# A change to a kernel

A Trainium2 kernel in raw Bass. Each change is traced through the code before it is run; then its result is given, and at the end why.

## The inputs

From the reference program:

~~~python
kernel_name = 'mk_adaln_ffn_d4_seqx_r4_2518c5'
~~~

The reference program's inputs, by name, type and shape:

~~~text
x: float32 [4, 512, 512]
fside_BxSxS_0: float32 [4, 512, 512]
cond_512: float32 [4, 128]
L0_cond_w: float32 [512]
L0_cond_u: float32 [512]
L0_ffn_w1: float32 [2048, 512]
L0_ffn_b1: float32 [2048]
L0_ffn_ln_g: float32 [2048]
L0_ffn_ln_b: float32 [2048]
L0_ffn_w2: float32 [512, 2048]
L0_ffn_b2: float32 [512]
L1_cond_w: float32 [512]
L1_cond_u: float32 [512]
L1_ffn_w_up: float32 [1024, 512]
L1_ffn_w_down: float32 [512, 1024]
L2_cond_w: float32 [512]
L2_cond_u: float32 [512]
L2_ffn_W_gate: float32 [8, 512]
L2_ffn_w_gate_proj: float32 [8, 512, 256]
L2_ffn_w_up_proj: float32 [8, 512, 256]
L2_ffn_w_down_proj: float32 [8, 256, 512]
L3_cond_w: float32 [512]
L3_cond_u: float32 [512]
L3_ffn_SU_ug: float32 [512]
L3_ffn_SU_dp: float32 [2048]
L3_ffn_Wscale_ug: float32 [4096]
L3_ffn_Wscale_dp: float32 [512]
L3_ffn_W_up: float32 [2048, 512]
L3_ffn_W_gate: float32 [2048, 512]
L3_ffn_W_down: float32 [512, 2048]
~~~

## The kernel

This version passes the check below. Parts that the changes do not touch are left out, as marked.

~~~python
from contextlib import ExitStack
import concourse.bass as bass
from concourse import mybir
F32 = mybir.dt.float32
F32R = mybir.dt.float32r
BF16 = mybir.dt.bfloat16
F16 = mybir.dt.float16
U32 = mybir.dt.uint32
ALU = mybir.AluOpType
ACT = mybir.ActivationFunctionType
AXIS = mybir.AxisListType
ds = bass.ds
P = 128
LAYERS = 4
BATCH, TIME, CH = 4, 512, 512
TOK = BATCH * TIME
CT = CH // P
TILES = TOK // P
TPB = TIME // P
UNITS = CT * BATCH
FF0, FF1, FF3 = 2048, 1024, 2048
EXPERTS, EXP_H = 8, 256
CHUNK = EXP_H
NCHUNK = 8
HT = CHUNK // P
GU = CT * CHUNK
DN = HT * CH
WCOLS = 2 * GU + DN
UP_PIECE = 8 * EXP_H
UP_AHEAD = CT * EXPERTS // 8
NB = 2 * TOK // P + EXPERTS - 1
WCOL = 2 * EXP_H
ROUTE_CONSTANTS = (("before", P), ("number", P), ("index", EXPERTS), ("lane", 1), ("token", TILES), ("of_expert", EXPERTS), ("block_of_expert", 1))
ROUTE_COLS = sum(width for _, width in ROUTE_CONSTANTS)
EPS = 1e-5
ROUND = 12582912.0
ROUND16 = 12582912.0 + 0x6600
OF_HALF = 1536.0
EXP_LN_TABLES = "natural_log_exp_and_others"
class Sem:
    def __init__(self, sem, step, start=0):
        self.sem, self.step, self.start, self.total = sem, step, start, start
    @property
    def inc(self):
        self.total += self.step
        return self.sem, self.step
    def at(self, i):
        return self.sem, self.start + (i + 1) * self.step
def due(j, lag, n, every=1):
    i, left = divmod(j - lag, every)
    return range(i, i + 1) if left == 0 and 0 <= i < n else ()
class Core:
    def __init__(self, nc, ctx):
        self.nc, self.ctx, self.events, self.free = nc, ctx, {}, []
    def event(self, name, step=1):
        if name not in self.events:
            if self.free:
                left = self.free.pop()
                self.events[name] = Sem(left.sem, step, left.total)
            else:
                self.events[name] = Sem(self.ctx.enter_context(self.nc.semaphore(name)), step)
# ... lines 62 to 69 left out
    def sb(self, scope, name, shape, dtype):
        return scope.enter_context(self.nc.sbuf_tensor(name, shape, dtype))
    def pair(self, scope, name, shape, dtype):
        return [self.sb(scope, f"{name}{s}", shape, dtype) for s in range(2)]
    def banks(self, scope, name, shape, dtype=F32):
        return scope.enter_context(self.nc.psum_tensor(name, shape, dtype))
# ... lines 76 to 79 left out
class Tables:
    def __init__(self, core, scope, c, d, bank):
        self.c, self.d, self.bank, self.events = c, d, bank, core.event
        sb = lambda n, k: core.sb(scope, n, [P, k], F32)
# ... lines 84 to 86 left out
        self.loaded, self.constants, self.tf_sum = core.event("tab_loaded", 16), core.event("tab_constants"), core.event("tab_cond_sum")
        self.tf_done, self.decay_done = core.event("tab_tf"), core.event("tab_decay")
        self.vec, self.done = core.event("tab_vector"), core.event("tab_done")
    def load(self, eng):
        for src, dst in ((self.d["cond"], self.cond), (self.d["w"], self.w_cols), (self.d["u"], self.c["u16"]),
                         (self.d["had"], self.h128), (self.d["ident"], self.c["ident"])):
            eng.dma_start(dst[:, :], src).then_inc(*self.loaded.inc)
    def cond_sum(self, eng):
        eng.wait_ge(*self.loaded.at(4))
        eng.wait_ge(*self.constants.at(0))
        eng.matmul(self.bank[:, 0:BATCH], self.c["ones"][:, :], self.cond[:, :], start=True, stop=True).then_inc(*self.tf_sum.inc)
    def functions(self, eng):
        eng.wait_ge(*self.constants.at(0))
# ... lines 100 to 105 left out
    def set_constants(self, eng):
# ... lines 107 to 114 left out
        eng.memset(c["ones"][:, :], 1.0).then_inc(*self.constants.inc)
    def of_units(self, eng):
        c = self.c
        eng.wait_ge(*self.loaded.at(4))
        eng.tensor_copy(c["H128"][:, :], self.h128[:, :])
# ... lines 120 to 144 left out
class WholeTransform:
    def __init__(self, core, scope, src, dst, h, bank, name):
        self.src, self.dst, self.h, self.bank = src, dst, h, bank
        self.a, self.out = (core.pair(scope, f"{name}_{n}", [P, CH], F32) for n in ("a", "out"))
# ... lines 149 to 159 left out
    def evacuate(self, eng, i, p):
# ... lines 161 to 163 left out
        eng.activation(self.out[p][:, :], self.bank[:, :], ACT.Copy).then_inc(*self.out_done.inc)
# ... lines 165 to 187 left out
class Wkv:
    def __init__(self, core, scope, c, d, out, layer, slots, gate=None, preloads=(), banks=(),
                 first=0, count=UNITS, tiles=None, added=()):
        self.preloads, self.layer, self.c, self.banks = preloads, layer, c, banks
        self.core, self.slots, self.gate, self.count = core, slots, gate, count
# ... lines 193 to 195 left out
        self.tag = f"wkv{layer}_{first}_"
# ... lines 197 to 203 left out
        buf = lambda n: tiles(n) if tiles else [core.sb(scope, f"wkv{layer}_{n}{p}", [P, TIME], F32) for p in range(slots)]
        self.k, self.ek, self.eu, self.ekv = buf("k"), buf("ek"), buf("eu"), buf("ekv")
        self.fd, self.bd, self.fn, self.bn = buf("fd"), buf("bd"), buf("fn"), buf("bn")
    def E(self, name):
        return self.e.setdefault(name, self.core.event(self.tag + name))
# ... lines 209 to 321 left out
    def den_on_tensor(self, eng, i, p):
        bank = self.banks[0]
# ... lines 324 to 326 left out
        if i >= 1:
            eng.wait_ge(*self.E("num_out" if len(self.banks) == 1 and "num" not in self.added else "den_out").at(i - 1))
        parts = (self.eu, self.fd) if "both" in self.added else (self.eu, self.fd, self.bd)
        for t, part in enumerate(parts):
            last = eng.matmul(bank[:, :], self.c["ident"][:, :], part[p][:, :], start=t == 0, stop=part is parts[-1])
        last.then_inc(*self.E("den").inc)
    def num_on_tensor(self, eng, i, p):
        bank = self.banks[-1]
        eng.wait_ge(*self.E("euv").at(i))
        eng.wait_ge(*self.E("scan_n").at(i))
        if len(self.banks) == 1:
# ... lines 338 to 340 left out
        for t, part in enumerate((self.k, self.fn, self.bn)):
            last = eng.matmul(bank[:, :], self.c["ident"][:, :], part[p][:, :], start=t == 0, stop=t == 2)
# ... lines 343 to 369 left out
        eng.tensor_tensor(fd, fd, self.bd[p][:, :], ALU.add).then_inc(*self.E("both").inc)
# ... lines 371 to 375 left out
    def recip(self, eng, i, p):
        self.recip_ln(eng, i, p)
        if self.banks:
# ... lines 379 to 383 left out
    def take_den(self, eng, i, p):
        fd = self.fd[p][:, :]
        eng.wait_ge(*self.done("den", i))
        eng.activation(fd, self.banks[0][:, :] if self.banks else fd, ACT.Relu, bias=self.c["minus_tiny"][:, :]).then_inc(*self.E("den_out").inc)
# ... lines 388 to 393 left out
        eng.activation(r0, fd, ACT.Ln, bias=self.c["tiny"][:, :]).then_inc(*self.E("ln").inc)
    def take_num(self, eng, i, p):
        eng.wait_ge(*self.E("num").at(i))
        eng.activation(self.fn[p][:, :], self.banks[-1][:, :], ACT.Copy).then_inc(*self.E("num_out").inc)
# ... lines 398 to 400 left out
        eng.activation(r0, r0, ACT.Exp, scale=-1.0).then_inc(*self.E("recip").inc)
# ... lines 402 to 404 left out
    def newton(self, eng, i, p):
# ... lines 406 to 409 left out
        eng.scalar_tensor_tensor(fd, fd, 2.0, r0, ALU.subtract, ALU.mult).then_inc(*self.E("newton").inc)
    def quotient(self, eng, i, p):
        fn, fd = self.fn[p][:, :], self.fd[p][:, :]
        eng.wait_ge(*self.E("newton").at(i))
        eng.wait_ge(*(self.E("num_out").at(i) if self.banks and "num" not in self.added else self.done("num", i)))
        eng.scalar_tensor_tensor(fn, fn, self.neg_gain[:, ds(i, 1)], fd, ALU.mult, ALU.mult).then_inc(*self.E("ratio").inc)
    def gated(self, eng, i, p):
        fn = self.fn[p][:, :]
        eng.wait_ge(*self.E("ratio").at(i))
        eng.tensor_tensor(fn, self.gate[:, ds(i * TIME, TIME)], fn, ALU.mult).then_inc(*self.E("gated").inc)
    def store(self, eng, i, p):
        eng.wait_ge(*self.E("ratio" if self.gate is None else "gated").at(i))
# ... lines 422 to 427 left out
def front(core, c, d, z_out, down_mid):
# ... lines 429 to 431 left out
    E = lambda n: e.setdefault(n, core.event(f"front_{n}"))
# ... lines 433 to 436 left out
    with ExitStack() as s:
        gate = core.sb(s, "gate", [P, CT * TOK], F32)
        sums_of_wkv = [core.banks(s, f"front_wkv{k}", [P, TIME]) for k in range(2)]
        w = Wkv(core, s, c, d, z_out, 0, SLOTS, gate, banks=sums_of_wkv)
        raw = core.pair(s, "front_abs", [P, PIECE], F32)
# ... lines 442 to 448 left out
        p_sum = core.banks(s, "front_psum", [P, 512])
        tables = Tables(core, s, c, d, p_sum)
        p_h = core.banks(s, "front_ph", [P, CH])
# ... lines 452 to 460 left out
        def _(eng):
# ... lines 462 to 488 left out
        def _(eng):
# ... lines 490 to 509 left out
        def _(eng):
            def gates(slabs):
                for k in slabs:
                    eng.wait_ge(*x_in.at(k))
                    eng.activation(gate[:, k * TOK:(k + 1) * TOK], c["x"][:, k, :], ACT.Sigmoid).then_inc(*gate_done.inc)
# ... lines 515 to 540 left out
        def _(eng):
# ... lines 542 to 585 left out
def layer0(core, c, d, z_in, wkv_out, tern):
    nc = core.nc
    e = {}
    def E(name):
        return e.setdefault(name, core.event(f"l0_{name}"))
# ... lines 591 to 594 left out
    with ExitStack() as s:
        pair = lambda n, w, dt=F32: core.pair(s, f"l0_{n}_", [P, w], dt)
        col = lambda n: core.pair(s, f"l0_{n}_", [P, 1], F32)
        z, qt1 = pair("z", CH), pair("qt1_", CH, BF16)
        qm1 = z
        a, n, qt2 = pair("a", FF0), pair("n", FF0), pair("qt2_", FF0, BF16)
        ident16, ident16_ready = core.sb(s, "l0_ident16", [P, P], F16), E("ident16")
        y = pair("y", CH)
        diag = [core.sb(s, "l0_diag", [P, P], F32)] * 2
# ... lines 604 to 609 left out
        p_z = p_t = core.banks(s, "l0_pz", [P, CH])
        p_a = core.banks(s, "l0_pa", [P, FF0])
        p_y = p_x = core.banks(s, "l0_py", [P, CH])
        w = Wkv(core, s, c, d, wkv_out, 1, 2, preloads=("recip",),
                banks=[core.banks(s, f"l0_wkv{k}", [P, TIME]) for k in range(2)])
# ... lines 615 to 619 left out
        def _(eng):
# ... lines 621 to 643 left out
        def _(eng):
            def rows_of_z(i, p):
# ... lines 646 to 648 left out
                for k in range(CT):
                    last = eng.transpose(p_z[:, k * P:(k + 1) * P], z[p][:, k * P:(k + 1) * P], c["ident"][:, :])
# ... lines 651 to 657 left out
            def bias(i, p):
                if i == 0:
                    eng.wait_ge(*bias_in.at(0))
                eng.wait_ge(*E("diag").at(i))
# ... lines 662 to 665 left out
                for m in range(FF0 // 512):
                    eng.matmul(p_a[:, m * 512:(m + 1) * 512], diag[p][:, :], rows["b1"][:, m * 512:(m + 1) * 512],
# ... lines 668 to 691 left out
            def cols_of_y(i, p):
                eng.wait_ge(*E("y").at(i))
                for k in range(CT):
                    last = eng.transpose(p_x[:, k * P:(k + 1) * P], y[p][:, k * P:(k + 1) * P], c["ident"][:, :])
# ... lines 696 to 716 left out
        def _(eng):
# ... lines 718 to 729 left out
            def diagonal(i, p):
# ... lines 731 to 733 left out
                eng.activation(diag[p][:, :], c["ident"][:, :], ACT.Identity, scale=rdq1[p][:, :]).then_inc(*E("diag").inc)
# ... lines 735 to 791 left out
        def _(eng):
# ... lines 793 to 811 left out
        def _(eng):
# ... lines 813 to 844 left out
            def inverse1(i, p):
                eng.wait_ge(*E("dq1").at(i))
                if i >= 2:
                    eng.wait_ge(*E("diag").at(i - 2))
# ... lines 849 to 884 left out
            eng.tensor_copy(ident16[:, :], c["ident"][:, :]).then_inc(*ident16_ready.inc)
# ... lines 886 to 927 left out
def layer1(core, c, d, ratio, wkv_out, down_mid, down_full, load_up):
    nc = core.nc
    e = {}
    def E(name):
        return e.setdefault(name, core.event(f"l1_{name}"))
    OT = FF1 // P
    r_in = core.dma_event("l1_ratio_loaded")
    with ExitStack() as s:
        pair = lambda n, w, dt=F32: core.pair(s, f"l1_{n}_", [P, w], dt)
        col = lambda n: core.pair(s, f"l1_{n}_", [P, 1], F32)
        rt, gate = pair("rt", CH), pair("gate", CH)
        z = gate
        qm1, qt1 = pair("qm1_", CH), pair("qt1_", CH, BF16)
        h, sums, hh, hl = pair("h", FF1), pair("sums", FF1), pair("hh", FF1, F32R), pair("hl", FF1, F32R)
        ident16, ident16_ready = core.sb(s, "l1_ident16", [P, P], F16), E("ident16")
        qm2, qt2, y = pair("qm2_", FF1), pair("qt2_", FF1, BF16), pair("y", CH)
        m1, c1, dq1, ds1 = (col(x) for x in ("m1", "c1", "dq1", "ds1"))
        m2, iv2, c2, dq2 = (col(x) for x in ("m2", "iv2", "c2", "dq2"))
        p_z = p_t = core.banks(s, "l1_pz", [P, CH])
        p_u = core.banks(s, "l1_pu", [P, FF1])
        p_g = core.banks(s, "l1_pg", [P, FF1])
        p_y = p_x = core.banks(s, "l1_py", [P, CH])
        p_h = core.banks(s, "l1_ph", [P, CH])
# ... lines 951 to 960 left out
        w = Wkv(core, s, c, d, wkv_out, 2, 2, preloads=("recip",), added=("both", "later", "num"),
                banks=[core.banks(s, "l1_wkv", [P, TIME])])
        block = s.enter_context(nc.Block())
        @block.sync
        def _(eng):
# ... lines 966 to 988 left out
        def _(eng):
# ... lines 990 to 1015 left out
            def half_hadamard_h(i, p, m):
                for k in range(CT):
                    for t, part in enumerate((hh, hl)):
                        last = eng.matmul(p_g[:, m * 512:(m + 1) * 512], part[p][:, m * 512 + k * P:m * 512 + (k + 1) * P],
# ... lines 1020 to 1043 left out
            def cols_of_y(i, p):
                eng.wait_ge(*E("y").at(i))
                for k in range(CT):
                    last = eng.transpose(p_x[:, k * P:(k + 1) * P], y[p][:, k * P:(k + 1) * P], c["ident"][:, :])
# ... lines 1048 to 1071 left out
        def _(eng):
# ... lines 1073 to 1091 left out
            def split_h(i, p):
# ... lines 1093 to 1097 left out
                eng.activation(hh[p][:, :], sums[p][:, :], ACT.Copy).then_inc(*E("hh").inc)
# ... lines 1099 to 1109 left out
            def gate_row(i, p):
                if i >= 2:
                    eng.wait_ge(*E("rows_of_z").at(i - 2))
                eng.activation(t3(gate[p][:, :]), x_tile(i), ACT.Sigmoid).then_inc(*E("gate").inc)
# ... lines 1114 to 1148 left out
        def _(eng):
# ... lines 1150 to 1157 left out
        def _(eng):
            def gated(i, p):
                eng.wait_ge(*r_in[p].at(i // 2))
                eng.wait_ge(*E("gate").at(i))
                eng.tensor_tensor(z[p][:, :], gate[p][:, :], rt[p][:, :], ALU.mult).then_inc(*E("z").inc)
# ... lines 1163 to 1169 left out
            def differences(i, p):
# ... lines 1171 to 1174 left out
                eng.tensor_tensor(sums[p][:, FF1 // 2:], first, second, ALU.subtract).then_inc(*E("difference").inc)
# ... lines 1176 to 1207 left out
            def low_h(i, p):
# ... lines 1209 to 1211 left out
                eng.tensor_tensor(hl[p][:, :], sums[p][:, :], hh[p][:, :].bitcast(F32), ALU.subtract).then_inc(*E("hl").inc)
# ... lines 1213 to 1223 left out
            eng.tensor_copy(ident16[:, :], c["ident"][:, :]).then_inc(*ident16_ready.inc)
            hadamard_blocks(eng, H_built, H, c["H128"], 1)
# ... lines 1226 to 1232 left out
                for i in due(j, 2, TILES):
                    w.quotient(eng, i, i % w.slots)
                for i in due(j, 2, TILES):
                    low_h(i, i % 2)
                for i in due(j, 1, TILES):
                    scales1(i, i % 2)
                for i in due(j, 0, TILES):
                    w.scan_d(eng, i, i % w.slots)
                for i in due(j, 1, TILES):
                    w.products(eng, i, i % w.slots)
                for i in due(j, 4, TILES):
                    residual(i, i % 2)
                for i in due(j, 0, TILES):
                    gated(i, i % 2)
                for i in due(j, 2, TILES):
                    max2(i, i % 2)
                for i in due(j, 0, TILES):
                    w.scan_n(eng, i, i % w.slots)
                for i in due(j, 2, TILES):
                    scales2(i, i % 2)
                for i in due(j, 0, TILES):
                    w.cap(eng, i, i % w.slots)
                for i in due(j, 1, TILES):
                    w.newton(eng, i, i % w.slots)
class Chain:
    def __init__(self, core, name, length):
        self.event, self.length, self.n = core.event(name), length, 0
    def __call__(self, eng, instruction, i):
        k = self.n % self.length
        self.n += 1
        instruction.then_inc(*self.event.inc)
        eng.wait_ge(self.event.sem, self.event.start + i * self.length + k + 1)
class LayerStart:
    def __init__(self, core, scope, d, up_front):
        self.d, self.flat = d, up_front[:, :, :].rearrange("p k n -> p (k n)")
        self.raw = self.flat[:, 0:WCOLS]
        rows = [self.flat[:, WCOLS + t * CH:WCOLS + (t + 1) * CH] for t in range(TPB + CT + HT)]
        self.parts, self.g, self.h = rows[0:TPB], rows[TPB:TPB + CT], rows[TPB + CT:]
# ... lines 1271 to 1277 stand in the diff
        for dst, name in ((self.ws[:, :, :, :].rearrange("p a b t -> p (a b t)"), "wscale_ug"), (self.out_s[:, :], "wscale_dp"),
                          (self.su[:, :, :].rearrange("p b t -> p (b t)"), "su_dp"), (self.su_ug[:, :], "su_ug")):
            eng.dma_start(dst, self.d[name]).then_inc(*self.in_.inc)
    def load_weights(self, eng, i):
        eng.dma_start(self.raw[:, 0:2 * GU], self.d["gated"][ds(i * (P // BATCH), P), :]).then_inc(*self.w_in.inc)
        eng.dma_start(self.raw[:, 2 * GU:].rearrange("p (h n) -> p h n", h=HT),
                      self.d["down3"][ds(i * (CHUNK // BATCH), CHUNK), :]
                      .rearrange("(h p) n -> p h n", p=P)).then_inc(*self.w2_in[i // BATCH % 2].inc)
class LayerInput:
    def __init__(self, core, scope, c, d, ratio, banks, spare, start):
        self.core, self.c, self.d, self.ratio = core, c, d, ratio
        self.zhi = core.sb(scope, "zhi3", [P, CT, TOK], F32R)
        self.zlo = core.sb(scope, "zlo3", [P, CT, TOK], F32R)
        self.g = start.g
# ... lines 1292 to 1298 stand in the diff
        self.gathered = core.queue_event("in3_gathered", 2 * TPB)
    def E(self, name):
        return self.e.setdefault(name, self.core.event(f"in3_{name}"))
    def high(self, i):
        return self.zhi[:, :, i * TIME:(i + 1) * TIME]
    def low(self, i):
        return self.zlo[:, :, i * TIME:(i + 1) * TIME]
    def x(self, n):
        return self.c["x"][:, n % CT, n // CT * TIME:(n // CT + 1) * TIME]
    def load_ratio(self, eng, i):
        ratio = self.ratio.rearrange("p (k t) -> p k t", k=CT)
        if i >= 1:
            eng.wait_ge(*self.gathered[(i - 1) % 2 * TPB + TPB - 1].at((i - 1) // 2 * 2 + 1))
        eng.dma_start(self.high(i).bitcast(F32), ratio[:, :, i * TIME:(i + 1) * TIME]).then_inc(*self.ratio_in[i].inc)
    def gather(self, eng, i):
        for t in range(TPB):
            if i >= 2:
                eng.wait_ge(*self.E("cols_of_y").at(CT * (i - 2) + CT - 1))
            for k in range(2):
                at = bass.IndirectOffsetOnAxis(ap=self.c["moe_source"][k][:, i * TPB + t:i * TPB + t + 1], axis=0)
                eng.indirect_dma_start(self.parts[i % 2][k][t], None, self.d["expert_out"], at).then_inc(*self.gathered[i % 2 * TPB + t].inc)
    def diagonals(self, eng, i):
        if i >= 1:
            eng.wait_ge(*self.E("cols_of_y").at(CT * (i - 1) + CT - 1))
        for t in range(TPB):
            for k in range(2):
                weight = self.c["moe_weight"][:, i * TPB + t, k:k + 1]
                last = eng.tensor_scalar(self.diag[k][t][:, :], self.c["ident"][:, :], weight, None, ALU.mult)
        last.then_inc(*self.E("diag").inc)
    def cols_of_y(self, eng, i):
        eng.wait_ge(*self.E("diag").at(i))
        for t in range(TPB):
            eng.wait_ge(*self.gathered[i % 2 * TPB + t].at(i // 2 * 2 + 1))
            for o in range(CT):
                for k in range(2):
                    last = eng.matmul(self.banks[:, o, t * P:(t + 1) * P], self.parts[i % 2][k][t][:, o * P:(o + 1) * P],
                                      self.diag[k][t][:, :], start=k == 0, stop=k == 1)
# ... lines 1336 to 1373 stand in the diff
    def z(self, eng, n):
        k, g = n % CT, self.g[n % CT][:, :]
        if k == 0:
            eng.wait_ge(*self.ratio_in[n // CT].at(0))
# ... lines 1378 to 1383 stand in the diff
        eng.tensor_tensor(self.low(n // CT)[:, k, :], g, self.high(n // CT)[:, k, :].bitcast(F32), ALU.subtract).then_inc(*self.E("z_low").inc)
    def gated(self, eng, i):
        n = CT * i
        self.residual(eng, n)
        self.residual(eng, n + 1)
# ... lines 1389 to 1401 stand in the diff
            eng.tensor_tensor(self.low(i)[:, j, :], self.banks[:, j, :], self.high(i)[:, j, :].bitcast(F32), ALU.subtract).then_inc(*self.E("low").inc)
def experts(core, c, d, ratio, ratio3, up_front, up_in, block, start):
    nc = core.nc
    e = {}
    def E(name, step=1):
        return e.setdefault(name, core.event(f"moe_{name}", step))
    ZRS, GATES, ROWS, ZTS, ZCS, HS, OUTS = UNITS, 4, 7, 4, 3, 3, 3
    const_in = E("constants", 16)
    ratio_in = core.dma_event("moe_ratio_loaded", ZRS)
    down_in, back_in = E("down_loaded", 16), E("up_back_loaded", 16)
    table_in, row_sent = E("table_loaded", 16), core.dma_event("moe_row_stored", ROWS)
    block_in, out_sent = core.queue_event("moe_block_gathered", ZTS), core.dma_event("moe_out_stored", OUTS)
    DOWN_PIECES, DOWN_PIECE = 4, HT * EXPERTS * CH // 4
    TURN, PER_TURN = 5, 2
    TURNS = -(-NB // TURN)
    chain = Chain(core, "rt_chain", 2 * TPB + 1)
    links = Chain(core, "rt_links", 1)
    with ExitStack() as s:
        up_back = core.sb(s, "moe_up_back", [P, CT // 2, EXPERTS * WCOL], F32)
        up = [t[:, k, :] for t in (up_front, up_back) for k in range(CT // 2)]
        down_w = core.sb(s, "moe_down", [P, HT * EXPERTS * CH], F32)
        turn = core.sb(s, "rt_turn", [P, CT, P + EXPERTS], F32)
        consts = core.sb(s, "rt_consts", [P, ROUTE_COLS], F32)
        columns_of, at = {}, 0
        for name, width in ROUTE_CONSTANTS:
            columns_of[name], at = consts[:, at:at + width], at + width
        before, number, index, lane = (columns_of[n] for n in ("before", "number", "index", "lane"))
        token, of_expert, block_of_expert = (columns_of[n] for n in ("token", "of_expert", "block_of_expert"))
        number16 = core.sb(s, "rt_number16", [P, P], F16)
        first_slot = core.sb(s, "rt_first_slot", [P, EXPERTS], F32)
        small = lambda n, k, dt=F32: core.sb(s, f"rt_{n}", [P, TPB, k], dt)
        logit, top_i = small("logit", 8), small("top_i", 8, U32)
        top = core.sb(s, "rt_top", [P, TILES, EXPERTS], F32)
        picked = core.sb(s, "rt_picked", [P, 2, TPB, EXPERTS], F32)
        of_batch_sum, mask = core.sb(s, "rt_of_batch", [P, EXPERTS], F32), [small(f"mask{p}_", 8) for p in range(2)]
        apart = core.sb(s, "rt_apart", [P, TILES], F32)
        chosen, moved = (core.sb(s, f"rt_{n}", [P, 2, TILES, EXPERTS], F32) for n in ("chosen", "moved"))
        so_far = [core.sb(s, f"rt_so_far{b}", [P, EXPERTS], F32) for b in range(BATCH + 1)]
        weight, source = c["moe_weight"], c["moe_source"]
        slot, slot_block, slot_row, there = (core.sb(s, f"rt_{n}", [P, 2, TILES], F32) for n in ("slot", "slot_block", "slot_row", "there"))
# ... lines 1442 to 1450 left out
        psum = core.banks(s, "moe_psum", [P, 8 * 512])
        banks = [psum[:, k * 512:(k + 1) * 512] for k in range(8)]
        turned = psum[:, :].rearrange("p (t k n) -> p t k n", t=TPB, k=CT)
        p_rank, p_count = banks[0][:, P + EXPERTS:], banks[2][:, P + EXPERTS:]
        p_slots = [turned[:, TPB - 2 if b == BATCH - 1 else TPB - 1, 2:4, P + EXPERTS:P + EXPERTS + P // 2] for b in range(BATCH)]
        p_list = banks[4][:, P + EXPERTS:P + EXPERTS + NB]
        p_zt, p_gu, p_ht, p_eo = banks[0:2], banks[2:4], banks[4:6], banks[6:8]
# ... lines 1458 to 1462 left out
        with ExitStack() as r:
# ... lines 1464 to 1467 left out
            hc = core.pair(r, "moe_hc", [P, EXP_H], F32)
# ... lines 1469 to 1482 left out
        def _(eng):
# ... lines 1484 to 1544 left out
        def _(eng):
# ... lines 1546 to 1590 left out
            def cols_of_z(j):
# ... lines 1592 to 1597 left out
                for k in range(CT):
                    last = eng.transpose(p_zt[j % 2][:, k * P:(k + 1) * P], zt[j % ZTS][:, k * P:(k + 1) * P], c["ident"][:, :])
# ... lines 1600 to 1614 left out
            def cols_of_h(j):
# ... lines 1616 to 1618 left out
                for k in range(HT):
                    last = eng.transpose(p_ht[j % 2][:, k * P:(k + 1) * P], sg[j % HS][:, k * P:(k + 1) * P], c["ident"][:, :])
# ... lines 1621 to 1690 left out
        def _(eng):
            def gate(n):
                if n >= GATES:
                    eng.wait_ge(*E("z").at(n - GATES))
                eng.activation(g[n % GATES][:, :], x_unit(n), ACT.Sigmoid).then_inc(*E("gate").inc)
            def weights():
                eng.wait_ge(*E("apart").at(0))
                for k, sign in ((0, 1.0), (1, -1.0)):
                    eng.activation(weight[:, :, k], apart[:, :], ACT.Sigmoid, scale=sign).then_inc(*E("weight").inc)
            def take_in_slot(b):
                eng.wait_ge(*E("in_slots").at(b))
                eng.activation(in_slot[:, b, :].rearrange("p (a n) -> p a n", a=2), p_slots[b], ACT.Copy).then_inc(*E("in_slot").inc)
            def rows(b):
# ... lines 1704 to 1706 left out
                for t in range(TPB):
# ... lines 1708 to 1712 left out
                    eng.activation(zrow[i % ROWS][:, :].rearrange("p (k n) -> p k n", k=CT), turned[:, t, :, 0:P], ACT.Copy).then_inc(*E("zrow").inc)
            def take_z(j):
# ... lines 1715 to 1717 left out
                eng.activation(zc[j % ZCS][:, :], p_zt[j % 2][:, :], ACT.Copy).then_inc(*E("zc").inc)
# ... lines 1719 to 1723 left out
            def take_h(j):
# ... lines 1725 to 1727 left out
                eng.activation(hc[j % 2][:, :], p_ht[j % 2][:, 0:EXP_H], ACT.Copy).then_inc(*E("hc").inc)
            def out(j):
# ... lines 1730 to 1732 left out
                eng.activation(eo[j % OUTS][:, :], p_eo[j % 2][:, :], ACT.Copy).then_inc(*E("eo").inc)
            for n in range(2 * CT):
                gate(n)
            for b in range(BATCH):
                rows(b)
                for n in range((b + 2) * CT, (b + 3) * CT if b + 2 < BATCH else 0):
                    gate(n)
# ... lines 1740 to 1801 left out
        def _(eng):
# ... lines 1803 to 1833 left out
        def _(eng):
            def z(n):
                eng.wait_ge(*ratio_in[n % ZRS].at(n // ZRS))
                eng.wait_ge(*E("gate").at(n))
# ... lines 1838 to 1882 left out
            def weights_apart():
                eng.tensor_tensor(apart[:, :], top[:, :, 0], top[:, :, 1], ALU.subtract).then_inc(*E("apart").inc)
            def tables():
                link = lambda ins: links(eng, ins, links.n)
                eng.wait_ge(*E("counts").at(0))
                eng.tensor_tensor(count[:, :], p_count[:, 0:EXPERTS], first_slot[:, :], ALU.subtract).then_inc(*E("counted").inc)
# ... lines 1889 to 1893 left out
                link(eng.tensor_tensor(starts, ends[:, :], blocks, ALU.subtract))
# ... lines 1895 to 1905 left out
            def sources():
                link = lambda ins: links(eng, ins, links.n)
                link(eng.scalar_tensor_tensor(shift_of[:, :], starts, float(P), first_slot[:, :], ALU.mult, ALU.subtract))
# ... lines 1909 to 1992 left out
    def over(eng, *what):
        for name in what:
# ... lines 1995 to 1999 left out
            elif name == "sources":
                eng.wait_ge(*E("sources").at(0))
                for k in range(2):
                    eng.wait_ge(*E("weight").at(k))
# ... lines 2004 to 2008 left out
def gated_ffn(core, c, d, ratio, block, before, start):
    nc = core.nc
    e = {}
    def E(name, step=1):
        return e.setdefault(name, core.event(f"ffn3_{name}", step))
# ... lines 2014 to 2016 left out
    with ExitStack() as s:
        raw, wh = start.raw, core.pair(s, "ffn3_wh", [P, WCOLS], F32R)
        wl = core.pair(s, "ffn3_wl", [P, WCOLS], F32R)
        hf = start.h
        hh = [core.pair(s, f"ffn3_hh{t}_", [P, TIME], F32R) for t in range(HT)]
        hl = [core.pair(s, f"ffn3_hl{t}_", [P, TIME], F32R) for t in range(HT)]
        ws, su, out_s = start.ws, start.su, start.out_s
        gate_s = core.sb(s, "ffn3_gate_scale", [P, NCHUNK, BATCH], F32)
        up_s = core.sb(s, "ffn3_up_scale", [P, NCHUNK, BATCH], F32)
        gate_c = core.pair(s, "ffn3_gate_chunk", [P, HT], F32)
        p_g = [core.banks(s, f"ffn3_pg{t}", [P, TIME]) for t in range(HT)]
        p_u = [core.banks(s, f"ffn3_pu{t}", [P, TIME]) for t in range(HT)]
        p_o = core.banks(s, "ffn3_po", [P, CT, TIME])
        inp = LayerInput(core, s, c, d, ratio, p_o, (wh[1], wl[1]), start)
        def chunk_w(parts, slot, which, k, o):
            at = {"gate": k * CHUNK, "up": GU + k * CHUNK, "down": 2 * GU + k * CH}[which] + o * P
            return parts[slot // BATCH][:, at:at + P]
        @block.sync
        def _(eng):
# ... lines 2036 to 2048 left out
            for j in range(N + 6):
                if j == 1:
                    before(eng, "ratios")
                for i in due(j, 0, BATCH):
                    inp.load_ratio(eng, i)
# ... lines 2054 to 2060 left out
        def _(eng):
            def high(i, slot):
                if slot % BATCH:
                    return
                eng.wait_ge(*w_in.at(i // BATCH))
                eng.wait_ge(*w2_in[slot // BATCH].at(i // U))
                if i >= U:
                    eng.wait_ge(*E("down").at(i - U + BATCH - 1))
                elif i == BATCH:
                    eng.wait_ge(*inp.E("cols_of_y").at(UNITS - 1))
                eng.activation(wh[slot // BATCH][:, :], raw[:, :], ACT.Copy).then_inc(*w_hi.inc)
            def silu(i, slot, t):
                eng.wait_ge(*E(f"gate{t}").at(i))
# ... lines 2074 to 2080 left out
            def high_h(i, slot, t):
# ... lines 2082 to 2085 left out
                eng.activation(hh[t][slot % 2][:, :], hf[t], ACT.Copy).then_inc(*E(f"hh{t}").inc)
            high(0, 0)
            inp.gate_and_round(eng, 0)
            inp.round_transformed(eng, 0)
            silu(0, 0, 0)
            high_h(0, 0, 0)
            inp.gate_and_round(eng, 1)
            silu(0, 0, 1)
            high_h(0, 0, 1)
            inp.round_transformed(eng, 1)
            silu(1, 1, 0)
            high_h(1, 1, 0)
            inp.gate_and_round(eng, 2)
            silu(1, 1, 1)
            high_h(1, 1, 1)
            inp.round_transformed(eng, 2)
            silu(2, 2, 0)
            high_h(2, 2, 0)
            inp.gate_and_round(eng, 3)
            silu(2, 2, 1)
            high_h(2, 2, 1)
            inp.round_transformed(eng, 3)
            high(BATCH, BATCH)
            for i in range(3, N):
                for t in range(HT):
                    silu(i, i % U, t)
                for t in range(HT):
                    high_h(i, i % U, t)
                if i % BATCH == 1 and i + 3 < N:
                    high(i + 3, (i + 3) % U)
        @block.gpsimd
        def _(eng):
            def low(i, slot):
                if slot % BATCH:
                    return
                eng.wait_ge(*w_hi.at(i // BATCH))
                eng.tensor_tensor(wl[slot // BATCH][:, :], raw[:, :], wh[slot // BATCH][:, :].bitcast(F32),
                                  ALU.subtract).then_inc(*w_lo.inc)
            def low_h(i, slot):
                for t in range(HT):
                    eng.wait_ge(*E(f"hh{t}").at(i))
                    eng.tensor_tensor(hl[t][slot % 2][:, :], hf[t], hh[t][slot % 2][:, :].bitcast(F32),
                                      ALU.subtract).then_inc(*E(f"hl{t}").inc)
            before(eng, "results", "sources")
            for b in range(BATCH):
                inp.gather(eng, b)
            for i in range(N):
                low_h(i, i % U)
                if i == 2:
                    low(BATCH, BATCH)
                if i % BATCH == 1 and i > BATCH and i + 3 < N:
                    low(i + 3, (i + 3) % U)
        @block.tensor
        def _(eng):
            def product(i, slot, which, t):
                tok = slice(slot % BATCH * TIME, (slot % BATCH + 1) * TIME)
                ps, free, done = (p_g[t], f"silu{t}", f"gate{t}") if which == "gate" else (p_u[t], f"h{t}", f"up{t}")
                eng.wait_ge(*w_lo.at(i // BATCH))
                if i >= 1:
                    eng.wait_ge(*E(free).at(i - 1))
                n = 0
                for k in range(CT):
                    if i < BATCH:
                        eng.wait_ge(*inp.E("low").at(CT * i + k))
                    for part, z in ((wh, inp.zhi), (wh, inp.zlo), (wl, inp.zhi)):
                        last = eng.matmul(ps[:, :], chunk_w(part, slot, which, k, t), z[:, k, tok],
                                          start=(n == 0), stop=(n == 3 * CT - 1))
                        n += 1
                last.then_inc(*E(done).inc)
            def gate_up(i, slot):
                for t in range(HT):
                    product(i, slot, "gate", t)
                    product(i, slot, "up", t)
            def down(i, slot):
                for t in range(HT):
                    eng.wait_ge(*E(f"hl{t}").at(i))
                if i >= 1:
                    eng.wait_ge(*E("x").at(i - 1))
                for o in range(CT):
                    n = 0
                    for k in range(HT):
                        for w, h in ((wh, hh), (wh, hl), (wl, hh)):
                            last = eng.matmul(p_o[:, o, :], chunk_w(w, slot, "down", k, o), h[k][slot % 2][:, :],
                                              start=(n == 0), stop=(n == 3 * HT - 1))
                            n += 1
                last.then_inc(*E("down").inc)
            def next_cols(i):
                eng.wait_ge(*inp.E("low").at(CT * i - 1))
                inp.cols_of_y(eng, i)
            before(eng, "zc", "h", "hc", "eo")
# ... lines 2176 to 2189 stand in the diff
            product(1, 1, "up", 1)
# ... lines 2191 to 2198 stand in the diff
            product(2, 2, "up", 1)
            eng.wait_ge(*E("x").at(1))
            inp.fwht(eng, 3)
            for i in range(3, N + 1):
                if i < N:
                    gate_up(i, i % U)
                if i == 3:
                    eng.wait_ge(*inp.E("low").at(UNITS - 1))
# ... lines 2207 to 2213 stand in the diff
                    eng.wait_ge(*E("silu1").at(i - U + BATCH - 1))
                eng.tensor_copy(gate_c[slot // BATCH][:, :], gate_s[:, :, :].rearrange("p b t -> p (b t)")[:, ds(i, HT)]).then_inc(*E("chunk_scale").inc)
            def hidden(i, slot, t):
                eng.wait_ge(*E(f"up{t}").at(i))
                eng.wait_ge(*E(f"silu{t}").at(i))
                if i >= 1:
                    eng.wait_ge(*E(f"hl{t}").at(i - 1))
                    eng.wait_ge(*E(f"hh{t}").at(i - 1))
                scale = up_s[:, :, :].rearrange("p b t -> p (b t)")[:, ds(i - slot % BATCH + t, 1)]
                eng.scalar_tensor_tensor(hf[t], p_u[t][:, :], scale, hf[t],
                                         ALU.mult, ALU.mult).then_inc(*E(f"h{t}").inc)
            def add(i, slot):
                tb = slot % BATCH
                x = c["x"][:, :, tb * TIME:(tb + 1) * TIME]
                eng.wait_ge(*E("down").at(i))
                if i >= 1:
                    eng.wait_ge(*E("x").at(i - 1))
                for o in range(CT):
                    last = eng.scalar_tensor_tensor(x[:, o, :], p_o[:, o, :], out_s[:, o:o + 1], x[:, o, :],
                                                    ALU.mult, ALU.add)
                last.then_inc(*E("x").inc)
            def first_low():
                eng.wait_ge(*w_hi.at(0))
                eng.tensor_tensor(wl[0][:, :], raw[:, :], wh[0][:, :].bitcast(F32), ALU.subtract).then_inc(*w_lo.inc)
            inp.diagonals(eng, 0)
            before(eng, "results")
            link = Chain(core, "ffn_scales_chain", 1)
            eng.tensor_scalar(gate_s[:, :, 0:HT], ws[:, 1, :, :], CH ** -0.5, None, ALU.mult)
            eng.tensor_scalar(out_s[:, :], out_s[:, :], FF3 ** -0.5, None, ALU.mult)
            link(eng, eng.tensor_tensor(up_s[:, :, 0:HT], ws[:, 0, :, :], su[:, :, :], ALU.mult), 0)
            eng.tensor_scalar(up_s[:, :, 0:HT], up_s[:, :, 0:HT], CH ** -0.5, None, ALU.mult).then_inc(*E("scales").inc)
            eng.wait_ge(*E("scales").at(0))
            chunk_scale(0, 0)
            first_low()
            inp.gated(eng, 0)
            inp.diagonals(eng, 1)
            inp.low_transformed(eng, 0)
            hidden(0, 0, 0)
            inp.gated(eng, 1)
            inp.diagonals(eng, 2)
            hidden(0, 0, 1)
            inp.low_transformed(eng, 1)
            hidden(1, 1, 0)
            inp.gated(eng, 2)
            inp.diagonals(eng, 3)
            add(0, 0)
            hidden(1, 1, 1)
            inp.low_transformed(eng, 2)
            hidden(2, 2, 0)
            inp.gated(eng, 3)
            add(1, 1)
            hidden(2, 2, 1)
            inp.low_transformed(eng, 3)
# ... lines 2267 to 2273 left out
def build(nc, d, out):
    ctx = ExitStack()
    with ctx:
        core = Core(nc, ctx)
        ratio = nc.dram_tensor("ratio", [P, LAYERS * CT * TOK], F32).ap()
# ... lines 2279 to 2283 left out
        sb = lambda n, shape, dt=F32: core.sb(ctx, n, shape, dt)
        c = {
            "ident": sb("ident", [P, P]), "ones": sb("ones", [P, P]),
# ... lines 2287 to 2289 left out
            "H128": sb("H128", [P, P], F32R),
# ... lines 2291 to 2294 left out
        constants = sb("constants", [P, 7])
        for k, n in enumerate(("neg_round", "pos_round", "minus_half", "tiny", "minus_tiny", "neg_of_half", "pos_round16")):
            c[n] = constants[:, k:k + 1]
# ... lines 2298 to 2307 left out
        with ExitStack() as s:
# ... lines 2309 to 2311 left out
            for j, name in enumerate(("wut", "wdt")):
                parts += [(d["wud"][:, j, k:k + PART], c[name][:, k:k + PART], 2 + j) for k in range(0, CT * FF1, PART)]
            core.over("tab_", "front_", "wkv0_", "down_first_", "tern1_", "gate_done")
            layer0(core, c, d, of_layer(0), of_layer(1),
                   Ternary(core, c, "tern2", [t[:, :] for t in core.pair(s, "tern2_raw", [P, PART], F32)], parts))
# ... lines 2317 to 2328 left out
def kernel(**inputs):
# ... lines 2330 to 2337 left out
    def chunked(gate, up):
        parts = [w.reshape(NCHUNK, CT, P, CHUNK).transpose(0, 2, 1, 3).reshape(NCHUNK * P, GU) for w in (gate, up)]
# ... lines 2340 to 2353 left out
    arrays = {
# ... lines 2355 to 2360 left out
        "ident": np.eye(P, dtype=np.float32),
# ... lines 2362 to 2367 left out
        "route": np.concatenate([route[name] for name, _ in ROUTE_CONSTANTS], axis=1),
# ... lines 2369 to 2373 left out
        "su_ug": column(I["L3_ffn_SU_ug"]), "su_dp": column(I["L3_ffn_SU_dp"]),
# ... lines 2375 to 2384 left out
~~~

## The check

Each version is built for the chip and then run in the instruction-level simulator with its race detector on. The run must end, and the outputs must be finite and agree with the reference within bounds. A version can fail by a data race, a semaphore race, a deadlock, NaN or inf, wrong values, a read of memory that it has not written, or a refusal by the build. The simulator fills memory that was never written with NaN and refuses most reads of bytes that still belong to an earlier tile. The race detector takes semaphore waits and drains, with what follows from them, as order. Queue order serves between TensorE's matmuls and transposes, except in the row-tile case below; on another engine it does not order a compute instruction's write after an earlier compute instruction's read, whatever the distance. It also counts as data races, when nothing orders them, two engines on one PSUM bank and 32-partition quadrant, reads included; two matmuls from different row tiles of one tiling mode into one bank and quadrant; and two Pool instructions in which different Q7 cores both read or both write the same 16 partitions, the cores being counted from each operand's start partition. A wait on an engine's compute instruction covers its earlier compute instructions. Most reads of SBUF or PSUM bytes last written under another tensor's name are refused, padding included.

## Change 1, to the kernel above

~~~diff
--- before.py
+++ after.py
@@ -1271,7 +1271,6 @@
         sb = lambda n, shape, dt=F32: core.sb(scope, n, shape, dt)
         self.ws, self.su = sb("ffn3_ws", [P, 2, NCHUNK, HT]), sb("ffn3_su", [P, NCHUNK, HT])
         self.out_s, self.su_ug = sb("ffn3_out_scale", [P, CT]), sb("in3_su", [P, CT])
-        self.minus_H = sb("in3_minus_H", [P, P], F32R)
         self.diag = [[sb(f"in3_diag{k}_{t}", [P, P]) for t in range(TPB)] for k in range(2)]
         self.in_, self.w_in, self.w2_in = core.event("ffn3_constants", 16), core.event("ffn3_weights_loaded", 16), core.dma_event("ffn3_down_loaded")
     def load_scales(self, eng):
@@ -1292,7 +1291,7 @@
         self.banks = banks
         self.ratio_in = [core.event(f"in3_ratio{b}", 16) for b in range(BATCH)]
         self.e = {}
-        self.minus_H, self.su, self.diag = start.minus_H, start.su_ug, start.diag
+        self.su, self.diag = start.su_ug, start.diag
         own = [start.parts, [core.sb(scope, f"in3_part{t}", [P, CH], F32)[:, :] for t in range(TPB)]]
         lent = [[spare[k][:, t * CH:(t + 1) * CH].bitcast(F32) for t in range(TPB)] for k in range(2)]
         self.parts = [own, lent]
@@ -1336,38 +1335,30 @@
                 if t == TPB - 1:
                     last.then_inc(*self.E("cols_of_y").inc)
     def fwht(self, eng, i):
-        eng.wait_ge(*self.E("minus_H").at(0))
         eng.wait_ge(*self.E("x").at(CT * i + CT - 1))
-        for k in range(CT):
-            eng.wait_ge(*self.E("z_low").at(CT * i + k))
-            for j in range(CT):
-                h = self.minus_H if (k & j).bit_count() % 2 else self.c["H128"]
-                for t, part in enumerate((self.high(i), self.low(i))):
-                    last = eng.matmul(self.banks[:, j, :], h[:, :], part[:, k, :],
-                                      start=(k + t == 0), stop=(k == CT - 1 and t == 1))
-                if k == CT - 1:
-                    last.then_inc(*self.E("fwht").inc)
+        for j in range(CT):
+            eng.wait_ge(*self.E("z_low").at(CT * i + j))
+            for t, part in enumerate((self.high(i), self.low(i))):
+                last = eng.matmul(self.banks[:, j, :], self.c["H128"][:, :], part[:, j, :], start=t == 0, stop=t == 1)
+            last.then_inc(*self.E("fwht").inc)
     def gate(self, eng, n):
         eng.wait_ge(*self.E("x").at(n))
         if n >= CT:
             eng.wait_ge(*self.E("z_low").at(n - CT))
         eng.activation(self.g[n % CT][:, :], self.x(n), ACT.Sigmoid).then_inc(*self.E("gate").inc)
     def z_high(self, eng, n):
-        eng.wait_ge(*self.E("z").at(n))
+        eng.wait_ge(*self.E("outer").at(n))
         eng.activation(self.high(n // CT)[:, n % CT, :], self.g[n % CT][:, :], ACT.Copy).then_inc(*self.E("z_high").inc)
     def gate_and_round(self, eng, i):
         n = CT * i
-        self.gate(eng, n)
         for k in range(CT):
-            if k + 1 < CT:
-                self.gate(eng, n + k + 1)
+            self.gate(eng, n + k)
+        for k in range(CT):
             self.z_high(eng, n + k)
     def round_transformed(self, eng, i):
         for j in range(CT):
             eng.wait_ge(*self.E("fwht").at(CT * i + j))
             eng.activation(self.high(i)[:, j, :], self.banks[:, j, :], ACT.Copy).then_inc(*self.E("high").inc)
-    def constants(self, eng):
-        eng.tensor_scalar(self.minus_H[:, :], self.c["H128"][:, :].bitcast(F32), -1.0, None, ALU.mult).then_inc(*self.E("minus_H").inc)
     def residual(self, eng, n):
         eng.wait_ge(*self.E("cols_of_y").at(n))
         eng.tensor_tensor(self.x(n), self.x(n), self.banks[:, n % CT, :], ALU.add).then_inc(*self.E("x").inc)
@@ -1378,6 +1369,17 @@
         eng.wait_ge(*self.E("gate").at(n))
         ratio = self.high(n // CT)[:, k, :].bitcast(F32)
         eng.scalar_tensor_tensor(g, g, self.su[:, k:k + 1], ratio, ALU.mult, ALU.mult).then_inc(*self.E("z").inc)
+    def inner(self, eng, i, pair):
+        n = CT * i + 2 * pair
+        eng.wait_ge(*self.E("z").at(n + 1))
+        even, odd = (self.g[(n + k) % CT][:, :] for k in range(2))
+        for k, op in enumerate((ALU.add, ALU.subtract)):
+            eng.tensor_tensor(self.banks[:, 2 * pair + k, :], even, odd, op).then_inc(*self.E("inner").inc)
+    def outer(self, eng, i):
+        eng.wait_ge(*self.E("inner").at(CT * i + CT - 1))
+        t = self.banks
+        for k, op in enumerate((ALU.add, ALU.add, ALU.subtract, ALU.subtract)):
+            eng.tensor_tensor(self.g[k][:, :], t[:, k % 2, :], t[:, 2 + k % 2, :], op).then_inc(*self.E("outer").inc)
     def z_low(self, eng, n):
         k, g = n % CT, self.g[n % CT][:, :]
         eng.wait_ge(*self.E("z_high").at(n))
@@ -1389,13 +1391,14 @@
         self.z(eng, n)
         self.residual(eng, n + 2)
         self.z(eng, n + 1)
-        self.z_low(eng, n)
         self.residual(eng, n + 3)
         self.z(eng, n + 2)
-        self.z_low(eng, n + 1)
+        self.inner(eng, i, 0)
         self.z(eng, n + 3)
-        self.z_low(eng, n + 2)
-        self.z_low(eng, n + 3)
+        self.inner(eng, i, 1)
+        self.outer(eng, i)
+        for k in range(CT):
+            self.z_low(eng, n + k)
     def low_transformed(self, eng, i):
         for j in range(CT):
             eng.wait_ge(*self.E("high").at(CT * i + j))
@@ -2176,14 +2179,14 @@
             inp.cols_of_y(eng, 0)
             inp.fwht(eng, 0)
             product(0, 0, "gate", 0)
+            next_cols(1)
             product(0, 0, "up", 0)
-            next_cols(1)
             product(0, 0, "gate", 1)
             product(0, 0, "up", 1)
             inp.fwht(eng, 1)
             product(1, 1, "gate", 0)
+            next_cols(2)
             product(1, 1, "up", 0)
-            next_cols(2)
             product(1, 1, "gate", 1)
             eng.wait_ge(*inp.E("x").at(CT * 2 + CT - 1))
             down(0, 0)
@@ -2191,8 +2194,8 @@
             eng.wait_ge(*E("x").at(0))
             inp.fwht(eng, 2)
             product(2, 2, "gate", 0)
+            next_cols(3)
             product(2, 2, "up", 0)
-            next_cols(3)
             product(2, 2, "gate", 1)
             eng.wait_ge(*inp.E("x").at(CT * 3 + CT - 1))
             down(1, 1)
@@ -2207,7 +2210,6 @@
                 down(i - 1, (i - 1) % U)
         @block.vector
         def _(eng):
-            inp.constants(eng)
             eng.wait_ge(*consts.at(3))
             def chunk_scale(i, slot):
                 if i >= U:
~~~

### Trace

1. Hunks in diff order.
 - `LayerStart.__init__`: drops the `in3_minus_H` tile, [P, P] F32R, 512 bytes a partition.
 - `LayerInput.__init__`: drops the `minus_H` alias.
 - `fwht`: from 32 matmuls with H128 or minus_H to 8 with H128 only; `fwht` now increments once per j.
 - `z_high` waits on `outer` instead of `z`. `gate_and_round` does four gates, then four z_highs. `constants` goes.
 - New `inner` and `outer` on VectorE, through `self.banks` (p_o, four banks) and `g`; new semaphores `inner` and `outer`.
 - `gated`: inner 0, inner 1, outer and four z_lows in a new order.
 - TensorE block: `next_cols(1)`, `(2)`, `(3)` each move ahead of `product(.., "up", 0)`.
 - VectorE block: the `inp.constants(eng)` call goes.

2. Removal of minus_H. Its writer `constants`, its reader `fwht` and its wait `eng.wait_ge(*self.E("minus_H").at(0))` all go together. No printed use remains. The wait ordered nothing else of weight: the wait on `x` right after it in `fwht` is on a later VectorE instruction and covers the same work. Space shrinks. `H128` is read by TensorE as before. Closed.

3. Is the arithmetic the same? Old: out[j] = sum over k of (-1)^popcount(k&j) · H·z_k. New inner: b0 = z0+z1, b1 = z0−z1, b2 = z2+z3, b3 = z2−z3. Outer with k = 0..3: b0+b2, b1+b3, b0−b2, b1−b3. For j = 3 that is z0−z1−z2+z3, the right signs, and j = 1 gives z0−z1+z2−z3. Then H128 acts on each block by itself. The algebra agrees.

4. Are the operands legal? `inner` has two fp32 SBUF inputs starting at partition 0 and an fp32 PSUM output, which VectorE may write. `outer` is `eng.tensor_tensor(self.g[k][:, :], t[:, k % 2, :], t[:, 2 + k % 2, :], op)` with `t = self.banks`: both tensor inputs lie in PSUM. The Trainium skill (PSUM page) says a VectorE instruction may take at most one tensor input from PSUM; with two, the second reads as zeros and no error is reported. On the chip every outer result would lose its second term. Whether the builder refuses this or the simulator models it is not shown by a printed line. This is one real fault, of uncertain form in the check.

5. Order inside `gated(i)`, i = 0, n = 0. Sequence: residual 0, 1; z 0; residual 2; z 1; residual 3; z 2; inner(0); z 3; inner(1); outer; z_low 0..3.
 inner(0) waits `z` at n+1 = 1, which covers residuals 0, 1 and 2, so the reads of banks 0 and 1 are complete before inner writes them. inner(1) waits z(3), which covers residual 3 and the reads of banks 2 and 3. outer waits `inner` at index 3: the bank writes and the g reads are done before outer reads banks and overwrites g. `cols_of_y` of the batch has ended by residual 3's wait. Closed within VectorE.

6. z_high, z_low, gate. z_high(n+k) waits `outer` at n+k, which follows every z through inner's waits, so `ratio` in `high(i)` has been read before it is overwritten. z_low waits `z_high` and writes `low`. gate(n) for n ≥ 4 waits `z_low` at n−4, which follows z_high, outer and inner on that g slot. The `outer` count per batch is 4, so index 4i+k is consistent; `inner` also gives 4 per batch. Closed.

7. fwht against outer. Matmul j writes bank j after `z_low` at 4i+j. VectorE issues z_low after all four outers, and the wait covers its earlier instructions, so outer's bank reads are ordered before it. Each bank has start at t = 0 and stop at t = 1, one group per bank. Closed for fwht.

8. Deadlock from the moved next_cols? next_cols(1) waits low(3), from low_transformed(0), which VectorE runs after diagonals(1) and before hidden(0,0,0). Only hidden needs "up" 0, so no cycle. ScalarE's gate_and_round(1) follows high_h(0,0,0), which needs hidden(0,0,0), which needs up 0, issued right after next_cols(1). next_cols(2) waits low(7), diag(2) and gathers; VectorE runs low_transformed(1) and diagonals(2) before hidden(1,1,0). next_cols(3) waits low(11), with diagonals(3) issued before it and hidden(2,2,0) after it. In each trip the gates need only x, so z never waits on z_high of its own batch. No cycle appears.

9. Who else writes p_o? `down` does: `last = eng.matmul(p_o[:, o, :], ...)` for o = 0..3, and `inp` was built with `p_o` as its banks. In the TensorE block: next_cols(2), product(1,1,"up",0), product(1,1,"gate",1), then
 `eng.wait_ge(*inp.E("x").at(CT * 2 + CT - 1))`
 `down(0, 0)`.
 That is x at index 11, incremented by residual(11), the fourth residual of gated(2). Formerly the banks were free once residual 11 had read them: z and z_low did not touch them. Now z(10), inner(2,0), z(11), inner(2,1) and outer(2) follow residual 11, and inner and outer use banks 0 to 3.

10. Does anything else hold down(0,0) behind outer(2)? Its own waits are `hl0` and `hl1` at 0; i = 0 skips the `x` wait. hl comes from GpSimd low_h(0), fed by high_h(0,0,·), issued on ScalarE before round_transformed(1) and gate_and_round(2). The product(1,1,"gate",1) before it needs low of batch 1 and silu1(0). None follows inner(2,·) or outer(2).
 In the other direction, inner(2,0) waits only z(9) and outer waits `inner`; neither waits `down`. VectorE's first wait on down(0,0) is in add(0,0), after gated(2) ends.
 So TensorE writing bank 0 and VectorE writing or reading bank 0 in all four quadrants are unordered. The data also suffer: down's sums can be overwritten by inner, or outer can read down's sums.

11. Does it recur? For batch 3, TensorE waits x at 15 and issues down(1,1). down(1,1) also waits hl(1) and E("x").at(0), from add(0,0), which precedes gated(3). Residual 15 precedes inner(3,0), so inner(3,·) and outer(3) are unordered with down(1,1) as well. For batches 0 and 1 no down lies between cols_of_y and fwht; those are clean.

12. Weighing. The unordered use of p_o between down(0,0) and inner/outer of batch 2 is on every schedule, since no semaphore links them, and the detector counts both the overlapping bytes and the bank. The two-PSUM-input outer is a second fault: by the skill it gives wrong numbers without an error; a refusal by the build remains possible and would come earlier. The data race is the forecast.

Verdict before the run: it fails with a data race (chance of passing: 3 in 100).

### Result

The version was refused by the build.

~~~text
AssertionError: tensor_tensor: in0 and in1 cannot both be in PSUM; an instruction reads at most one non-scalar input from PSUM (copy one to SBUF first)
  line 2211, in gated_ffn: @block.vector
  line 2250, in _: inp.gated(eng, 0)
  line 1399, in gated: self.outer(eng, i)
  line 1382, in outer: eng.tensor_tensor(self.g[k][:, :], t[:, k % 2, :], t[:, 2 + k % 2, :], op).then_inc(*self.E("outer").inc)
~~~

## Trying a fix

Step 4 found this: the refused `in0` and `in1` at line 1382 are `outer`'s two slices of `self.banks`. The intermediates need SBUF space; `low(i)`, idle until `z_low`, supplies it and also removes the bank use that raced in steps 9 to 11.

~~~diff
--- before.py
+++ after.py
@@ -1375,8 +1375,8 @@
         even, odd = (self.g[(n + k) % CT][:, :] for k in range(2))
         for k, op in enumerate((ALU.add, ALU.subtract)):
-            eng.tensor_tensor(self.banks[:, 2 * pair + k, :], even, odd, op).then_inc(*self.E("inner").inc)
+            eng.tensor_tensor(self.low(i)[:, 2 * pair + k, :].bitcast(F32), even, odd, op).then_inc(*self.E("inner").inc)
     def outer(self, eng, i):
         eng.wait_ge(*self.E("inner").at(CT * i + CT - 1))
-        t = self.banks
+        t = self.low(i).bitcast(F32)
         for k, op in enumerate((ALU.add, ALU.add, ALU.subtract, ALU.subtract)):
             eng.tensor_tensor(self.g[k][:, :], t[:, k % 2, :], t[:, 2 + k % 2, :], op).then_inc(*self.E("outer").inc)
@@ -1398,4 +1398,5 @@
         self.inner(eng, i, 1)
         self.outer(eng, i)
+        eng.wait_ge(*self.E("outer").at(n + CT - 1))
         for k in range(CT):
             self.z_low(eng, n + k)
~~~

Both inputs of `outer` now lie in SBUF, and after residual 11 or 15 VectorE leaves `p_o` alone, so `down` is ordered again. The new risk is `z_low` of blocks 0 and 1 overwriting what outer's third and fourth instructions read; the added wait on the batch's fourth `outer` closes it. No space is added. Left are the F32 view of an F32R tile, as `load_ratio` already uses, and unprinted lines; a pass is likely. Chance of passing: 88 in 100.

The patched version was refused by the build.

~~~text
DOES NOT COMPILE: [INTERNAL_ERROR] [NCC_INLA001] Unhandled exception with message: === BIR verification failed ===
Reason: Instruction output is consumed by FP32r matmult I-13834 but is not rounded to FP32r
Instruction: I-16756
Opcode: TensorTensor
Instruction Source: (TensorTensor: I-16756)Source Kernel "kernel:"File "kernel.py",line 1377
Output index: 0
Argument AP:
Access Pattern: [[8192,128],[1,512]]
Offset: 0
Memory Location: {zlo3}@SB<0,187744>(128x32768)#Internal DebugInfo: <zlo3||[128, 4, 2048]>
[cut]
~~~

### A second try, on top of the first

The run shows that the first fault is gone but the patch fell short: its new home for the intermediates is not allowed. The message names line 1377, `inner`'s tensor_tensor, writing an unrounded fp32 value of 512 columns at offset 0 of `zlo3`. A matmul reads that tile as F32R, and `z_low`'s later rounded write does not satisfy the verifier. The rest is cut. Writing F32R there would drop low bits. A repair needs plain F32 room, two rows beside the reused `g` rows, with one PSUM input per `outer`. So pair 0 goes to banks 0 and 1, and pair 1 to `g[0]` and `g[1]`, already read by `inner(0)`, which `z(n + 3)` covers. Banks in use until `outer` bring back the race of steps 9 to 11, so both TensorE waits before `down` must count `outer`, not `x`.

~~~diff
--- before.py
+++ after.py
@@ -1348,5 +1348,5 @@
         eng.activation(self.g[n % CT][:, :], self.x(n), ACT.Sigmoid).then_inc(*self.E("gate").inc)
     def z_high(self, eng, n):
-        eng.wait_ge(*self.E("outer").at(n))
+        eng.wait_ge(*self.E("outer").at(n // CT * CT + CT - 1))
         eng.activation(self.high(n // CT)[:, n % CT, :], self.g[n % CT][:, :], ACT.Copy).then_inc(*self.E("z_high").inc)
     def gate_and_round(self, eng, i):
@@ -1375,10 +1375,12 @@
         even, odd = (self.g[(n + k) % CT][:, :] for k in range(2))
         for k, op in enumerate((ALU.add, ALU.subtract)):
-            eng.tensor_tensor(self.low(i)[:, 2 * pair + k, :].bitcast(F32), even, odd, op).then_inc(*self.E("inner").inc)
+            half = self.g[k][:, :] if pair else self.banks[:, k, :]
+            eng.tensor_tensor(half, even, odd, op).then_inc(*self.E("inner").inc)
     def outer(self, eng, i):
         eng.wait_ge(*self.E("inner").at(CT * i + CT - 1))
-        t = self.low(i).bitcast(F32)
-        for k, op in enumerate((ALU.add, ALU.add, ALU.subtract, ALU.subtract)):
-            eng.tensor_tensor(self.g[k][:, :], t[:, k % 2, :], t[:, 2 + k % 2, :], op).then_inc(*self.E("outer").inc)
+        for k, op in ((2, ALU.subtract), (3, ALU.subtract), (0, ALU.add), (1, ALU.add)):
+            if k == 0:
+                eng.wait_ge(*self.E("outer").at(CT * i + 1))
+            eng.tensor_tensor(self.g[k][:, :], self.banks[:, k % 2, :], self.g[k % 2][:, :], op).then_inc(*self.E("outer").inc)
     def z_low(self, eng, n):
         k, g = n % CT, self.g[n % CT][:, :]
@@ -1398,5 +1400,4 @@
         self.inner(eng, i, 1)
         self.outer(eng, i)
-        eng.wait_ge(*self.E("outer").at(n + CT - 1))
         for k in range(CT):
             self.z_low(eng, n + k)
@@ -2190,5 +2191,5 @@
             product(1, 1, "up", 0)
             product(1, 1, "gate", 1)
-            eng.wait_ge(*inp.E("x").at(CT * 2 + CT - 1))
+            eng.wait_ge(*inp.E("outer").at(CT * 2 + CT - 1))
             down(0, 0)
             product(1, 1, "up", 1)
@@ -2199,5 +2200,5 @@
             product(2, 2, "up", 0)
             product(2, 2, "gate", 1)
-            eng.wait_ge(*inp.E("x").at(CT * 3 + CT - 1))
+            eng.wait_ge(*inp.E("outer").at(CT * 3 + CT - 1))
             down(1, 1)
             product(2, 2, "up", 1)
~~~

Each `outer` reads one bank and one F32 row, and neither `inner` nor `outer` writes an F32R tile. The wait at CT * i + 1 orders the reads of `g[0]` and `g[1]` before their overwriting; `z_high` waits for all four, since the order of writing changed. The `down` waits need gates, ratio loads and residuals that do not depend on the `down` held back, so no cycle appears. The remaining risk is in unprinted sync lines or a further fault that the refusals hid. Chance of passing: 87 in 100.

The patched version passed the check.

The run confirms that the patched version passes; it was not run on a chip. The patch cures the fault and keeps the two-stage transform. "two rows beside the reused `g` rows" overstates the need: with `even` overwritten by the sum, one spare row would do. In the first try, "VectorE leaves `p_o` alone" was too wide: `add` and `low_transformed` read it later, behind their waits on `down` and on `high`. Given up are the overlap of `down(0, 0)` and `down(1, 1)` with the last two `z` calls, `inner` and `outer` of batches 2 and 3, and `z_high`'s start before the fourth `outer`. No hunk was tested alone.

## Why change 1 failed

One rule decides: an instruction reads at most one non-scalar input from PSUM. It comes from the builder's message, and the PSUM page of the Trainium skill agrees for VectorE. `inner` passed because only its output is in PSUM. The version before the change built, so none of its VectorE instructions took two tensor inputs from PSUM: `fwht` formed the signed sums in TensorE's accumulation, and `residual` read one bank beside `x` in SBUF.

On a chip. The build refuses this version, so no program exists and nothing reaches a chip.

The trace in hindsight. Step 12 went wrong. Step 4 had quoted the deciding line, noted that "both tensor inputs lie in PSUM" and cited the rule. It then left the form of the failure open, and step 12 put the data race first, with a refusal only as "possible". Both operands are fixed when the instruction is built, and the check's list of failures names a refusal by the build. Such a refusal is met before any race detector can run, so it had to rank first. Step 8's "the gates need only x" is also too short, since `gate` waits `z_low` of the batch before as well; its finding of no cycle is unaffected.

The race of steps 9 to 11 on `p_o` is supported by the printed waits, but no run showed it. The patched version still uses banks 0 and 1 and orders both `down` calls behind `outer`. Its pass shows that this order suffices for the check, not that the race would have been reported without it.

To carry over. When a change routes intermediates through PSUM, check each VectorE instruction that consumes two of them: at most one tensor input may be in PSUM. An operand fault that the build refuses ranks ahead of any fault that needs a run.
